# A change to a kernel

A Trainium2 kernel in Tile for eight cores. Each change is traced through the code before it is run; then its result is given, and at the end why.

## The inputs

From the reference program:

~~~python
kernel_name = 'mk_seq_preln_d1_jaxref_r8_322291'
~~~

The reference program's inputs, by name, type and shape, before any split over the cores:

~~~text
L0_attn_x: bfloat16 [16, 512, 128]
L0_attn_Wq: bfloat16 [128, 128]
L0_attn_bq: bfloat16 [128]
L0_attn_Wk: bfloat16 [128, 128]
L0_attn_bk: bfloat16 [128]
L0_attn_Wv: bfloat16 [128, 128]
L0_attn_bv: bfloat16 [128]
L0_attn_Wo: bfloat16 [128, 128]
L0_attn_bo: bfloat16 [128]
L0_attn_relative_k: bfloat16 [255, 8]
L0_attn_relative_v: bfloat16 [255, 8]
L0_ffn_router_w: bfloat16 [128, 8]
L0_ffn_router_b: bfloat16 [8]
L0_ffn_w1: bfloat16 [8, 128, 256]
L0_ffn_b1: bfloat16 [8, 256]
L0_ffn_w2: bfloat16 [8, 256, 128]
L0_ffn_b2: bfloat16 [8, 128]
L0_ffn_sw1: bfloat16 [2, 128, 256]
L0_ffn_sb1: bfloat16 [2, 256]
L0_ffn_sw2: bfloat16 [2, 256, 128]
L0_ffn_sb2: bfloat16 [2, 128]
~~~

## The kernel

This version passes the check below.

~~~python
import math
import concourse.bass as bass
from concourse import mybir
from concourse.masks import make_identity
BF = mybir.dt.bfloat16
F32 = mybir.dt.float32
ACT = mybir.ActivationFunctionType
ALU = mybir.AluOpType
AX = mybir.AxisListType
ENG = mybir.EngineType
OFF = 505
UW = 1024
KW = 890
SCALE = 1.0 / math.sqrt(8.0)
def input_shard_spec():
    return {"L0_attn_x": ("core_a", None, None)}
def lstat(li):
    return 8 * (li // 2) + li % 2
def kernel(tc, ins, outs):
    nc = tc.nc
    PE, DVE, SC, PL, SP = nc.tensor, nc.vector, nc.scalar, nc.gpsimd, nc.sync
    out = outs[0]
    x = ins["L0_attn_x"]
    pid = nc.partition_id()
    q = pid % 4
    from contextlib import ExitStack
    es = ExitStack()
    with es:
        cst = es.enter_context(tc.sbuf_pool(name="cst", bufs=1))
        dram = es.enter_context(tc.tile_pool(name="dram", bufs=1, space=bass.MemoryType.DRAM))
        apool = es.enter_context(tc.sbuf_pool(name="apool", bufs=8))
        fes = ExitStack()
        fr = fes.enter_context(tc.sbuf_pool(name="fr", bufs=1))
        es.enter_context(tc.manual_schedule(engines={ENG.PE, ENG.Activation, ENG.DVE, ENG.Pool}))
        def mm(o, l, r, start, stop=True):
            return PE.matmul(o, l, r, start=start, stop=stop, skip_group_check=True)
        rk, rv = ins["L0_attn_relative_k"], ins["L0_attn_relative_v"]
        xt = fr.tile([128, 4, 8, 128], BF, name="xt")
        xv = x.rearrange("b (c p) d -> c p b d", p=128)
        wnat = fr.tile([128, 4, 128], BF, name="wnat")
        brow = cst.tile([1, 128], BF, name="brow")
        rkn = fr.tile([128, 2, 8], BF, name="rkn")
        def row(n):
            return ins[n].rearrange("(o d) -> o d", o=1)
        SP.dma_start(out=xt[:, 0], in_=xv[0])
        SC.dma_start(out=rkn[:, 0, :], in_=rk[0:128, :])
        SC.dma_start(out=rkn[0:127, 1, :], in_=rk[128:255, :])
        SP.dma_start(out=wnat[:, 0, :], in_=ins["L0_attn_Wk"][:, :])
        SP.dma_start(out=wnat[:, 1, :], in_=ins["L0_attn_Wq"][:, :])
        SP.dma_start(out=brow[0:1, :], in_=row("L0_attn_bq"))
        for c in range(1, 4):
            SP.dma_start(out=xt[:, c], in_=xv[c])
        SP.dma_start(out=wnat[:, 2, :], in_=ins["L0_attn_Wv"][:, :])
        SP.dma_start(out=wnat[:, 3, :], in_=ins["L0_attn_Wo"][:, :])
        QL = cst.tile([128, 3, 8, 8, 8, 4], BF, name="QL")
        ones = cst.tile([128, 8], BF, name="ones")
        DVE.memset(ones[:], 1.0)
        warm = cst.tile([128, 8], F32, name="warm")
        SC.activation(warm[:], ones[:], ACT.Exp)
        neghalf = cst.tile([128, 8], F32, name="neghalf")
        DVE.memset(neghalf[:], -0.5)
        euler = cst.tile([128, 8], F32, name="euler")
        DVE.memset(euler[:], math.e)
        ident = cst.tile([128, 128], BF, name="ident")
        make_identity(nc, ident[:])
        for c in range(2):
            DVE.memset(QL[:, c].rearrange("p l k b i -> p (l k b i)"), 0.0)
        extv = dram.tile([1024, 9], BF, name="extv")
        PL.dma_start(out=extv[0:129, 0:8], in_=rv[0:1, :].broadcast_to([129, 8]))
        PL.dma_start(out=extv[129:384, 0:8], in_=rv[:, :])
        PL.dma_start(out=extv[384:639, 0:8], in_=rv[:, :])
        PL.dma_start(out=extv[639:1024, 0:8], in_=rv[254:255, :].broadcast_to([385, 8]))
        PL.dma_start(out=extv[:, 8:9].rearrange("(p s) o -> p s o", p=128), in_=ones[:].unsqueeze(2))
        wbase = 6 - 2 * q
        maskh = cst.tile([128, 8], F32, name="maskh")
        DVE.tensor_reduce(maskh[:], ident[:].rearrange("p (f k d) -> p k f d", f=2, k=8), AX.XY, ALU.add)
        maskg = cst.tile([128, 4], F32, name="maskg")
        DVE.tensor_reduce(maskg[:], ident[:].rearrange("p (j g d) -> p g j d", j=4, g=4), AX.XY, ALU.add)
        selb = cst.tile([128, 8, 128], BF, name="selb")
        def build_selb():
            idv = ident[:].rearrange("p (f b k) -> p b f k", f=2, b=8)
            for b in range(8):
                PL.tensor_copy(selb[:, b, :].rearrange("p (m d) -> p m d", d=8).rearrange("p (f k) d -> p f k d", f=2),
                               idv[:, b].unsqueeze(3).broadcast_to([128, 2, 8, 8]))
        psS = es.enter_context(tc.psum_pool(name="psS", bufs=3))
        psA = es.enter_context(tc.psum_pool(name="psA", bufs=1))
        def ps2(dt=F32, n=1024):
            return psS.tile([128, n], dt, name="S")
        flip = [0]
        def ps1(dt=F32):
            flip[0] ^= 1
            return psA.tile([128, 512 if dt is F32 else 1024], dt, name="av" if flip[0] else "ar")
        wT = cst.tile([128, 4, 128], BF, name="wT")
        wc = fr.tile([128, 3, 128], BF, name="wc")
        wnm = fr.tile([128, 3], F32, name="wnm")
        wj = fr.tile([128, 128], BF, name="wj")
        bcol = cst.tile([128, 2], F32, name="bcol")
        xn = fr.tile([128, 4, 8, 128], BF, name="xn")
        xnT = fr.tile([128, 4, 1024], BF, name="xnT")
        KT = cst.tile([128, 4, 8, 128], BF, name="KT")
        KT2 = cst.tile([128, 2, 8, 128], BF, name="KT2")
        V = cst.tile([128, 4, 8, 128], BF, name="V")
        xnTo = fr.tile([128, 4, 8, 16, 2], BF, name="xnTo")
        Qall = fr.tile([128, 4, 8, 32], BF, name="Qall")
        Qli = fr.tile([128, 3, 8, 8, 4], BF, name="Qli")
        Qd = dram.tile([3, 128, 256], BF, name="Qd")
        Qx = cst.tile([128, 8, 8, 128], BF, name="Qx")
        stt = fr.tile([128, 4, 8, 6], F32, name="stt")
        rstd1 = fr.tile([128, 4, 8], F32, name="rstd1")
        var1 = fr.tile([128, 4, 8], F32, name="var1")
        def center(i):
            SC.activation(wj[:], wnat[:, i, :], ACT.Copy, scale=-1.0 / 128, accum_out=wnm[:, i:i + 1])
            SC.activation(wc[:, i, :], wnat[:, i, :], ACT.Identity, bias=wnm[:, i:i + 1])
        def bn(c, lo, hi):
            for i in range(lo, hi):
                DVE.bn_stats(stt[:, c, i, :], xt[:, c, i, :])
        def variance(pool, st, v, n, shape):
            d = pool.tile([128, *shape], F32, name=n + "d")
            sv = pool.tile([128, *shape], F32, name=n + "s")
            at = [slice(None)] * (1 + len(shape))
            DVE.tensor_tensor(d[:], st[(*at, 1)], st[(*at, 4)], ALU.subtract)
            DVE.scalar_tensor_tensor(sv[:], st[(*at, 2)], 128e-5, st[(*at, 5)], ALU.add, ALU.add)
            DVE.scalar_tensor_tensor(d[:], d[:], 0.25, d[:], ALU.mult, ALU.mult)
            DVE.scalar_tensor_tensor(v, sv[:], 1.0 / 128, d[:], ALU.mult, ALU.add)
        def chunk_var(c):
            variance(fr, stt[:, c], var1[:, c], f"a{c}", [8])
        def chunk_rstd(c):
            PL.tensor_tensor(rstd1[:, c], var1[:, c], neghalf[:], ALU.pow)
        def scale_x(eng, c, lo, hi):
            if eng is SC:
                for i in range(lo, hi):
                    SC.activation(xn[:, c, i, :], xt[:, c, i, :], ACT.Copy, scale=rstd1[:, c, i:i + 1])
            else:
                eng.tensor_tensor(xn[:, c, lo:hi, :], xt[:, c, lo:hi, :], rstd1[:, c, lo:hi].unsqueeze(2).broadcast_to([128, hi - lo, 128]), ALU.mult)
        def trans(c, hf, ev):
            p = ps1(BF)
            for i in range(4):
                PE.transpose(p[:, 128 * i:128 * i + 128], xn[:, c, 4 * hf + i, :], ident[:])
            ev(xnT[:, c, 512 * hf:512 * hf + 512], p[:, 0:512])
        def own(c):
            DVE.tensor_copy(xnTo[:, c].unsqueeze(3), xnT[:, c].rearrange("p (b i q e) -> p b i q e", b=8, i=16, q=4)[:, :, :, bass.ds(q, 1), :])
        def qproj(c):
            p = ps1()
            mm(p[:, 0:256], wT[:, 1, :], xnTo[:, c].rearrange("p b i e -> p (b i e)"), True)
            DVE.tensor_scalar(Qall[:, c].rearrange("p b l -> p (b l)"), p[:, 0:256], bcol[:, 0:1], None, ALU.add)
        def kproj(c, hf, ev):
            p = ps1()
            mm(p[:, 0:512], wT[:, 0, :], xnT[:, c, 512 * hf:512 * hf + 512], True)
            ev(KT[:, c, 4 * hf:4 * hf + 4, :].rearrange("p b r -> p (b r)"), p[:, 0:512])
        def kt2(c):
            DVE.tensor_scalar(KT2[:, c - 2].rearrange("p b r -> p (b r)"), KT[:, c].rearrange("p b r -> p (b r)"), bcol[:, 1:2], None, ALU.add)
        def qx(eng, c, lo, hi):
            for k in range(lo, hi):
                if eng is SC:
                    SC.activation(Qx[:, k, :, 32 * c:32 * c + 32], Qall[:, c], ACT.Copy, scale=maskh[:, k:k + 1])
                else:
                    eng.tensor_scalar(Qx[:, k, :, 32 * c:32 * c + 32], Qall[:, c], maskh[:, k:k + 1], None, ALU.mult)
        def rowpos(l):
            return 16 * (l // 2) + 8 * (1 - l % 2)
        def ql(c):
            PL.tensor_copy(Qli[:, c - 1], Qall[:, c].rearrange("p b (i l) -> p l b i", l=8))
            SP.dma_start(out=Qd[c - 1], in_=Qli[:, c - 1].rearrange("p l b i -> p (l b i)"))
            qv = Qd[c - 1].rearrange("(f k d) (l m) -> f l d k m", f=2, k=8, l=8)
            for l in range(8):
                for f in range(2):
                    SP.dma_start(out=QL[64 * f + rowpos(l):64 * f + rowpos(l) + 8, c - 1, l].rearrange("p k b i -> p k (b i)"), in_=qv[f, l])
        def chunk_v(c, hf):
            p = ps1()
            for i in range(4):
                mm(p[:, 128 * i:128 * i + 128], xnT[:, c, 512 * hf + 128 * i:512 * hf + 128 * i + 128], wT[:, 2, :], i == 0)
            DVE.tensor_tensor(V[:, c, 4 * hf:4 * hf + 4, :], p[:, 0:512].rearrange("p (t d) -> p t d", d=128),
                              bvb[:].unsqueeze(1).broadcast_to([128, 4, 128]), ALU.add)
        RkW = fr.tile([128, 1024], BF, name="RkW")
        RkT = cst.tile([128, 1024], BF, name="RkT")
        RkS = cst.tile([128, 1024], BF, name="RkS")
        extkr = fr.tile([128, 2, 16, 8], BF, name="extkr")
        kd = dram.tile([8, 1024], BF, name="kd")
        DVE.tensor_copy(extkr[:, 0], rkn[:, 0, :].unsqueeze(1).broadcast_to([128, 16, 8]))
        DVE.tensor_copy(extkr[0:127, 1], rkn[0:127, 1, :].unsqueeze(1).broadcast_to([127, 16, 8]))
        cp = DVE.tensor_copy
        prk = ps1(BF)
        PE.transpose(prk[:, 0:128], extkr[:, 0].rearrange("p h d -> p (h d)"), ident[:])
        PE.transpose(prk[:, 128:255], extkr[0:127, 1].rearrange("p h d -> p (h d)"), ident[0:127, 0:127])
        center(0)
        center(1)
        bn(0, 0, 8)
        chunk_var(0)
        chunk_rstd(0)
        DVE.tensor_copy(RkW[:, 384:639], prk[:, 0:255])
        PL.tensor_copy(RkW[:, 129:384], RkW[:, 384:639])
        PL.tensor_copy(RkW[:, 0:129], RkW[:, 384:385].broadcast_to([128, 129]))
        PL.tensor_copy(RkW[:, 639:1024], RkW[:, 638:639].broadcast_to([128, 385]))
        pw = ps1(BF)
        for i in range(2):
            PE.transpose(pw[:, 128 * i:128 * i + 128], wc[:, i, :], ident[:])
        PE.transpose(pw[:, 256:257], brow[:], ident[0:1, 0:1])
        DVE.tensor_scalar(wT[:, 0, :], pw[:, 0:128], SCALE, None, ALU.mult)
        DVE.tensor_copy(wT[:, 1, :], pw[:, 128:256])
        DVE.tensor_copy(bcol[:, 0:1], pw[:, 256:257])
        bn(1, 0, 6)
        scale_x(DVE, 0, 0, 6)
        scale_x(SC, 0, 6, 8)
        DVE.tensor_copy(bcol[:, 1:2], RkW[:, 638:639])
        trans(0, 0, cp)
        trans(0, 1, SC.copy)
        bn(1, 6, 8)
        chunk_var(1)
        chunk_rstd(1)
        DVE.tensor_copy(RkT[:, 0:1018], RkW[:, bass.ds(wbase, 1018)])
        own(0)
        bn(2, 0, 2)
        qproj(0)
        kproj(0, 0, SC.copy)
        kproj(0, 1, SC.copy)
        qx(DVE, 0, 0, 6)
        qx(SC, 0, 6, 8)
        PL.memset(QL[:, 2].rearrange("p l k b i -> p (l k b i)"), 0.0)
        SP.dma_start(out=kd[:, :], in_=RkW[0:8, :])
        for lh in range(4):
            ksrc = kd[:, bass.ds(wbase + (24 - 8 * lh), 993)]
            for f in range(2):
                SP.dma_start(out=RkS[64 * f + 16 * lh:64 * f + 16 * lh + 16, 25:1017],
                             in_=bass.AP(ksrc.tensor, ksrc.offset, [[1, 2], [1024, 8], [1, 992]]))
        bvb = cst.tile([128, 128], BF, name="bvb")
        SP.dma_start(out=bvb[:], in_=row("L0_attn_bv").broadcast_to([128, 128]))
        RV = cst.tile([128, KW, 9], BF, name="RV")
        vsrc = extv[bass.ds(wbase, KW + 127), :]
        SP.dma_start(out=RV[:].rearrange("p k d -> p (k d)"), in_=bass.AP(vsrc.tensor, vsrc.offset, [[9, 128], [1, KW * 9]]))
        def late_loads():
            bob = cst.tile([128, 128], BF, name="bob")
            SP.dma_start(out=bob[:], in_=row("L0_attn_bo").broadcast_to([128, 128]))
            xo = fr.tile([128, 4, 256], BF, name="xo")
            xov = x.rearrange("b (lb i q e) d -> lb b i q (e d)", lb=4, q=4, e=2)
            for lb in range(4):
                SP.dma_start(out=xo[:, lb, :].rearrange("p (o f) -> p o f", o=1), in_=xov[lb][:, :, bass.ds(q, 1), :])
            return bob, xo
        w1 = cst.tile([128, 10, 256], BF, name="w1")
        w2 = cst.tile([128, 10, 2, 128], BF, name="w2")
        rw = cst.tile([128, 8], BF, name="rw")
        rbb = cst.tile([128, 8], BF, name="rbb")
        b1n = cst.tile([20, 128], BF, name="b1n")
        b2n = cst.tile([10, 128], BF, name="b2n")
        def ffn_loads():
            SP.dma_start(out=w1[:, 0:2, :], in_=ins["L0_ffn_sw1"].rearrange("e d h -> d e h"))
            SP.dma_start(out=w2[:, 0:2], in_=ins["L0_ffn_sw2"].rearrange("e (c h) d -> h e c d", c=2))
            SP.dma_start(out=w1[:, 2:10, :], in_=ins["L0_ffn_w1"].rearrange("e d h -> d e h"))
            SP.dma_start(out=w2[:, 2:10], in_=ins["L0_ffn_w2"].rearrange("e (c h) d -> h e c d", c=2))
            SP.dma_start(out=rw[:], in_=ins["L0_ffn_router_w"][:, :])
            SP.dma_start(out=rbb[:], in_=row("L0_ffn_router_b").broadcast_to([128, 8]))
            SP.dma_start(out=b1n[0:4, :], in_=ins["L0_ffn_sb1"].rearrange("e (c h) -> (e c) h", c=2))
            SP.dma_start(out=b1n[4:20, :], in_=ins["L0_ffn_b1"].rearrange("e (c h) -> (e c) h", c=2))
            SP.dma_start(out=b2n[0:8, :], in_=ins["L0_ffn_b2"][:, :])
            SP.dma_start(out=b2n[8:10, :], in_=ins["L0_ffn_sb2"][:, :])
        xres = cst.tile([128, 4, 2, 128], F32, name="xres")
        ocs = [cst.tile([128, 8, 32], F32, name=f"oc{i}") for i in range(2)]
        ocn = cst.tile([128, 4, 2, 8, 16], BF, name="ocn")
        R = cst.tile([128, 128], F32, name="R")
        Rb = cst.tile([128, 128], BF, name="Rb")
        orel = cst.tile([128, 8, 32], BF, name="orel")
        OT = cst.tile([32, 8, 2, 8, 8], BF, name="OT")
        Ats = {}
        AVt = {}
        def pair(lb, c, s):
            if (lb, c) not in Ats:
                At = apool.tile([128, 32, 128], BF, name="At")
                Ats[(lb, c)] = At
            A = Ats[(lb, c)]
            lh, bq = s // 2, s % 2
            skip = 128 * c - (128 * lb + 64 * lh + 63) >= 127
            li0 = 32 * lb + 16 * lh
            S = psS.tile([128, 2, 512], F32, name="S")
            Sv = S[:].rearrange("p f (l b k) -> p f b l k", l=16, b=4)
            for b4 in range(4):
                b = 4 * bq + b4
                for f in range(2):
                    lo = 64 * f
                    kk = (KT2[lo:lo + 64, c - 2, b, :] if skip else KT[lo:lo + 64, c, b, :])
                    mm(Sv[:, f, b4], kk, Qx[lo:lo + 64, :, b, li0:li0 + 16].rearrange("p k l -> p l k"), b4 == 0)
            if not skip and lb == 0:
                for l in range(16):
                    u0 = 128 * c - lstat(li0 + l) + OFF
                    for f in range(2):
                        lo = 64 * f
                        mm(S[:, f, 32 * l:32 * l + 32], RkT[lo:lo + 64, u0:u0 + 128],
                           Qx[lo:lo + 64, :, 4 * bq:4 * bq + 4, li0 + l].rearrange("p k b -> p b k"), False)
            elif not skip:
                for g in range(2):
                    I = li0 // 8 + g
                    u0 = 128 * c - 32 * I + OFF
                    for f in range(2):
                        lo = 64 * f
                        mm(S[:, f, 256 * g:256 * g + 256], RkS[lo:lo + 64, u0:u0 + 128],
                           QL[lo:lo + 64, I // 4 - 1, :, :, 4 * bq:4 * bq + 4, I % 4].rearrange("p l k b -> p l b k"), False)
            SC.activation(A[:, 16 * lh:16 * lh + 16, :].rearrange("p l (f b m) -> p f l b m", f=2, b=2)[:, :, :, bq, :],
                          S[:].rearrange("p f (l m) -> p f l m", l=16), ACT.Exp)
        def av_part(lb, bq, c, alt=False):
            if c == 0:
                AVt[bq] = psS.tile([128, 4, 32, 4], F32, name="S") if alt else psA.tile([128, 4, 32, 4], F32, name="av")
            av = AVt[bq]
            A = Ats[(lb, c)][:].rearrange("p l (f b k) -> p f b l k", f=2, b=8)
            for b4 in range(4):
                b = 4 * bq + b4
                for j in range(4):
                    mm(av[32 * j:32 * j + 32, b4], V[:, c, b, 32 * j:32 * j + 32],
                       A[:, j // 2, b, :, 4 * (j % 2):4 * (j % 2) + 4], b4 == 0 and c == 0)
            if c == 3:
                o = ocs[lb % 2][:, 4 * bq:4 * bq + 4, :]
                DVE.tensor_scalar(o, av[:, :, :, 0], maskg[:, 0:1], None, ALU.mult)
                for g in range(1, 4):
                    DVE.scalar_tensor_tensor(o, av[:, :, :, g], maskg[:, g:g + 1], o, ALU.mult, ALU.add)
        def ar_part(lb, c, h):
            if c == 0 and h == 0:
                AVt["ar"] = psA.tile([128, 32, 9], F32, name="ar")
            ar = AVt["ar"]
            for l in range(16 * h, 16 * h + 16):
                kk = 128 * c - lstat(32 * lb + l) + OFF
                mm(ar[:, l, :], Ats[(lb, c)][:, l, :], RV[:, kk, :], l == 0 and c == 0)
            if c == 3 and h == 1:
                sl = slice(32 * lb, 32 * lb + 32)
                DVE.reciprocal(R[:, sl], ar[:, :, 8])
                DVE.tensor_tensor(orel[:].rearrange("p d l -> p l d"), ar[:, :, 0:8],
                                  R[:, sl].unsqueeze(2).broadcast_to([128, 32, 8]), ALU.mult)
                DVE.tensor_copy(Rb[:, sl], R[:, sl])
        def t1_part(lb, alt=False):
            t1 = (psS.tile([128, 2048], BF, name="S")[0:32, 0:1024].rearrange("p (d f b k) -> p d f b k", d=8, f=2, b=8) if alt
                  else psA.tile([32, 8, 2, 8, 8], BF, name="ar"))
            for d in range(8):
                PE.transpose(t1[:, d].rearrange("p f b k -> p (f b k)"), orel[:, d, :], ident[:])
            for f in range(2):
                DVE.tensor_copy(OT[:, :, f].rearrange("p b k d -> p d b k"), t1[:, :, f])
        def t2_part(lb, alt=False):
            sl = slice(32 * lb, 32 * lb + 32)
            oc = ocs[lb % 2]
            t2 = psS.tile([128, 1024], F32, name="S") if alt else psA.tile([128, 512], F32, name="ar")
            rel = t2[:, 256:384].bitcast(BF)
            for b in range(8):
                mm(t2[:, 32 * b:32 * b + 32], selb[:, b, :], Rb[:, sl], b == 0)
            for b in range(8):
                PE.transpose(rel[:, 32 * b:32 * b + 32], OT[:, b].rearrange("p f k d -> p (f k d)"), ident[0:32, 0:32])
            DVE.tensor_tensor(oc[:], oc[:], t2[:, 0:256].rearrange("p (b l) -> p b l", b=8), ALU.mult)
            DVE.tensor_tensor(ocn[:, lb].rearrange("p e b i -> p b i e"), oc[:].rearrange("p b (i e) -> p b i e", e=2),
                              rel.rearrange("p (b i e) -> p b i e", b=8, e=2), ALU.add)
        def vproj(c):
            chunk_v(c, 0)
            chunk_v(c, 1)
        def wv2():
            p = ps1(BF)
            PE.transpose(p[:, 0:128], wc[:, 2, :], ident[:])
            PE.transpose(p[:, 128:256], wnat[:, 3, :], ident[:])
            DVE.tensor_copy(wT[:, 2:4, :].rearrange("p a b -> p (a b)"), p[:, 0:256])
        hold = {}
        def xo_load():
            hold["bob"], hold["xo"] = late_loads()
        def residual():
            PL.tensor_tensor(xres[:], hold["xo"][:].rearrange("p b (e d) -> p b e d", e=2),
                             hold["bob"][:].unsqueeze(1).unsqueeze(1).broadcast_to([128, 4, 2, 128]), ALU.add)
            PL.tensor_scalar(w2[:, 0:2], w2[:, 0:2], 0.5, None, ALU.mult)
        def norm_x(c):
            scale_x(DVE, c, 0, 6)
            scale_x(PL, c, 6, 8)
        b1T = cst.tile([128, 20], F32, name="b1T")
        def bias1():
            p = ps1(BF)
            PE.transpose(p[:, 0:20], b1n[:], ident[0:20, 0:20])
            DVE.tensor_copy(b1T[:], p[:, 0:20])
        L = {}
        def open_late():
            fes.close()
            lt = es.enter_context(tc.sbuf_pool(name="lt", bufs=1, reuse_waits="tile"))
            L["hpool"] = es.enter_context(tc.sbuf_pool(name="hpool", bufs=6, reuse_waits="tile"))
            for n, sh, dt in (("x1", [4, 2, 128], F32), ("xn2", [8, 128], BF), ("xn2T", [8, 128], BF), ("comb", [8, 8], F32), ("combb", [8, 8], BF),
                              ("st2", [8, 6], F32), ("v2", [8], F32), ("m2", [8], F32), ("g", [8, 8], F32), ("m8", [8, 8], F32), ("sel", [8, 8], F32),
                              ("pr", [2, 8], F32), ("dif", [8], F32), ("vd", [8], F32), ("vs", [8], F32)):
                L[n] = lt.tile([128, *sh], dt, name=n)
            L["cT"] = lt.tile([10, 1024], BF, name="cT")
            PL.memset(L["cT"][:], 0.5)
            L["osb"] = [lt.tile([128, 2, 2, 128], BF, name=f"osb{i}") for i in range(2)]
            L["every"] = [lt.tile([128, 8, 512], BF, name=f"every{i}") for i in range(2)]
        def post1(lb):
            x1, st2, v2, m2, d, sv = L["x1"], L["st2"], L["v2"], L["m2"], L["vd"], L["vs"]
            p = ps2()
            for e in range(2):
                mm(p[:, 128 * e:128 * e + 128], ocn[:, lb, e].rearrange("p b i -> p (b i)"), wT[:, 3, :], e == 0)
            DVE.tensor_tensor(x1[:, lb], p[:, 0:256].rearrange("p (e d) -> p e d", e=2), xres[:, lb], ALU.add)
            t = slice(2 * lb, 2 * lb + 2)
            for e in range(2):
                DVE.bn_stats(st2[:, 2 * lb + e, :], x1[:, lb, e, :])
            DVE.tensor_tensor(d[:, t], st2[:, t, 1], st2[:, t, 4], ALU.subtract)
            DVE.scalar_tensor_tensor(sv[:, t], st2[:, t, 2], 128e-5, st2[:, t, 5], ALU.add, ALU.add)
            DVE.scalar_tensor_tensor(d[:, t], d[:, t], 0.25, d[:, t], ALU.mult, ALU.mult)
            DVE.scalar_tensor_tensor(v2[:, t], sv[:, t], 1.0 / 128, d[:, t], ALU.mult, ALU.add)
            PL.tensor_tensor(v2[:, t], v2[:, t], neghalf[:, 0:2], ALU.pow)
            DVE.tensor_tensor(m2[:, t], st2[:, t, 1], st2[:, t, 4], ALU.add)
            DVE.tensor_scalar_mul(m2[:, t], m2[:, t], 0.5)
        def post2(lb):
            x1, xn2, xn2T, v2, m2 = L["x1"], L["xn2"], L["xn2T"], L["v2"], L["m2"]
            for e in range(2):
                i = 2 * lb + e
                DVE.tensor_scalar(xn2[:, i, :], x1[:, lb, e, :], m2[:, i:i + 1], v2[:, i:i + 1], ALU.subtract, ALU.mult)
            p = ps2(BF, 2048)
            for e in range(2):
                PE.transpose(p[:, 128 * e:128 * e + 128], xn2[:, 2 * lb + e, :], ident[:])
            DVE.tensor_copy(xn2T[:, 2 * lb:2 * lb + 2, :].rearrange("p t d -> p (t d)"), p[:, 0:256])
        def post3(lb):
            g, m8, dif = L["g"], L["m8"], L["dif"]
            t = slice(2 * lb, 2 * lb + 2)
            p = ps2()
            for e in range(2):
                mm(p[:, 8 * e:8 * e + 8], L["xn2T"][:, 2 * lb + e, :], rw[:], e == 0)
            DVE.tensor_tensor(g[:, t], p[:, 0:16].rearrange("p (t e) -> p t e", t=2), rbb[:].unsqueeze(1).broadcast_to([128, 2, 8]), ALU.add)
            for e in range(2):
                DVE.max(m8[:, 2 * lb + e, :], g[:, 2 * lb + e, :])
            DVE.tensor_tensor(dif[:, t], m8[:, t, 1], m8[:, t, 0], ALU.subtract)
            PL.tensor_tensor(dif[:, t], euler[:, 0:2], dif[:, t], ALU.pow)
        def post4(lb):
            g, m8, dif, pr, sel, comb, combb = L["g"], L["m8"], L["dif"], L["pr"], L["sel"], L["comb"], L["combb"]
            t = slice(2 * lb, 2 * lb + 2)
            bc = [128, 2, 8]
            DVE.tensor_scalar(pr[:, 0, t], dif[:, t], 1.0, None, ALU.add)
            DVE.tensor_tensor(sel[:, t], g[:, t], m8[:, t, 0:1].broadcast_to(bc), ALU.is_ge)
            DVE.reciprocal(pr[:, 0, t], pr[:, 0, t])
            DVE.tensor_tensor(comb[:, t], g[:, t], m8[:, t, 1:2].broadcast_to(bc), ALU.is_ge)
            DVE.tensor_tensor(pr[:, 1, t], pr[:, 0, t], dif[:, t], ALU.mult)
            DVE.tensor_tensor(pr[:, 0, t], pr[:, 0, t], pr[:, 1, t], ALU.subtract)
            DVE.tensor_tensor(comb[:, t], comb[:, t], pr[:, 1, t].unsqueeze(2).broadcast_to(bc), ALU.mult)
            DVE.tensor_tensor(sel[:, t], sel[:, t], pr[:, 0, t].unsqueeze(2).broadcast_to(bc), ALU.mult)
            DVE.tensor_tensor(comb[:, t], comb[:, t], sel[:, t], ALU.add)
            DVE.tensor_copy(combb[:, t], comb[:, t])
            p = ps2(BF, 2048)
            for e in range(2):
                PE.transpose(p[0:8, 128 * e:128 * e + 128], combb[:, 2 * lb + e, :], ident[:])
            DVE.tensor_copy(L["cT"][0:8, 256 * lb:256 * lb + 256], p[0:8, 0:256])
        hs = {}
        def ffn_h(hf, e):
            p = psS.tile([128, 2, 512], F32, name="S")
            h = L["hpool"].tile([128, 2, 512], BF, name="h")
            for c in range(2):
                mm(p[:, c, :], w1[:, e, 128 * c:128 * c + 128], L["xn2T"][:, 4 * hf:4 * hf + 4, :].rearrange("p t d -> p (t d)"), True)
            for c in range(2):
                SC.activation(h[:, c, :], p[:, c, :], ACT.Gelu, bias=b1T[:, 2 * e + c:2 * e + c + 1])
            hs[(hf, e)] = h
        ys = {}
        def ffn_y(hf, e):
            h = hs.pop((hf, e))
            x1, comb = L["x1"], L["comb"]
            if e != 1:
                ys[0] = psA.tile([128, 512], F32, name="av" if e % 2 == 0 else "ar")
            y = ys[0]
            for t in range(4):
                for c in range(2):
                    mm(y[:, 128 * t:128 * t + 128], h[:, c, 128 * t:128 * t + 128], w2[:, e, c, :], t == 0 and c == 0 and e != 1)
                if e == 1:
                    tt = 4 * hf + t
                    mm(y[:, 128 * t:128 * t + 128], L["cT"][:, 128 * tt:128 * tt + 128], b2n[:], False)
            a = x1[:, 2 * hf:2 * hf + 2]
            if e == 1:
                DVE.tensor_tensor(a, a, y[:].rearrange("p (b e d) -> p b e d", b=2, e=2), ALU.add)
            elif e > 1:
                for t in range(4):
                    ai = x1[:, 2 * hf + t // 2, t % 2, :]
                    o = ai if e < 9 else L["osb"][hf][:, t // 2, t % 2, :]
                    DVE.scalar_tensor_tensor(o, y[:, 128 * t:128 * t + 128], comb[:, 4 * hf + t, e - 2:e - 1], ai, ALU.mult, ALU.add)
        ov = out.rearrange("(h b) (hf lb i q e) d -> hf h lb b i q (e d)", h=2, hf=2, lb=2, q=4, e=2)
        def gather(hf):
            every, osb = L["every"][hf], L["osb"][hf]
            with tc.collective(replica_groups=[list(range(8))], shared_outs=[every[:]], sems=1) as cc:
                (recv,) = cc.sems
                cc.remote_dma_broadcast_einops(every[:], osb[:].rearrange("p b e d -> p (b e d)"), remote_sem=recv, repeat="R p f -> S p R f")
                cc.wait_inc(recv, 16, acquire=[every[:]])
            for h in range(2):
                for lb in range(2):
                    SP.dma_start(out=ov[hf, h, lb], in_=every[:, 4 * h:4 * h + 4, 256 * lb:256 * lb + 256])
        def av(lb, bq, *cs):
            for c in cs:
                av_part(lb, bq, c)
        def ar(lb, *us):
            for u in us:
                ar_part(lb, u // 2, u % 2)
        def P0(*ns):
            for n in ns:
                pair(0, n // 4, n % 4)
        P0(0, 1)
        norm_x(1)
        bn(2, 2, 6)
        P0(2)
        trans(1, 0, cp)
        trans(1, 1, cp)
        bn(2, 6, 8)
        chunk_var(2)
        chunk_rstd(2)
        kproj(1, 0, cp)
        kproj(1, 1, cp)
        P0(3, 4)
        own(1)
        bn(3, 0, 4)
        qproj(1)
        ql(1)
        norm_x(2)
        bn(3, 4, 8)
        P0(5)
        trans(2, 0, cp)
        trans(2, 1, cp)
        chunk_var(3)
        chunk_rstd(3)
        P0(6)
        kproj(2, 0, cp)
        kproj(2, 1, cp)
        kt2(2)
        own(2)
        P0(7)
        qproj(2)
        P0(8)
        norm_x(3)
        ql(2)
        P0(9)
        trans(3, 0, cp)
        trans(3, 1, cp)
        P0(10)
        kproj(3, 0, cp)
        kproj(3, 1, cp)
        kt2(3)
        center(2)
        own(3)
        P0(11)
        qproj(3)
        qx(DVE, 1, 0, 8)
        wv2()
        ql(3)
        P0(12)
        build_selb()
        vproj(0)
        P0(13)
        vproj(1)
        xo_load()
        ffn_loads()
        P0(14, 15)
        vproj(2)
        vproj(3)
        for c in (2, 3):
            qx(PL, c, 0, 8)
        residual()
        bias1()
        def P(lb, j):
            for n in (2 * j, 2 * j + 1):
                if lb < 3:
                    pair(lb, n // 4, n % 4)
                else:
                    pair(lb, (n % 8) // 2, 2 * (n % 2) + n // 8)
        P(1, 0)
        av(0, 0, 0, 1)
        P(1, 1)
        av(0, 0, 2, 3)
        P(1, 2)
        ar(0, 0, 1)
        P(1, 3)
        av(0, 1, 0, 1)
        P(1, 4)
        av(0, 1, 2, 3)
        P(1, 5)
        ar(0, 2, 3)
        P(1, 6)
        ar(0, 4, 5)
        P(1, 7)
        ar(0, 6, 7)
        open_late()
        P(2, 0)
        av(1, 0, 0, 1)
        t1_part(0)
        P(2, 1)
        av(1, 0, 2, 3)
        t2_part(0)
        P(2, 2)
        ar(1, 0, 1)
        post1(0)
        P(2, 3)
        av(1, 1, 0, 1)
        post2(0)
        P(2, 4)
        av(1, 1, 2, 3)
        post3(0)
        P(2, 5)
        ar(1, 2, 3)
        P(2, 6)
        ar(1, 4, 5)
        post4(0)
        P(2, 7)
        ar(1, 6, 7)
        P(3, 0)
        av(2, 0, 0, 1)
        t1_part(1)
        P(3, 1)
        av(2, 0, 2, 3)
        t2_part(1)
        P(3, 2)
        ar(2, 0, 1, 2)
        post1(1)
        P(3, 3)
        av(2, 1, 0, 1, 2, 3)
        ar(2, 3)
        post2(1)
        P(3, 4)
        ar(2, 4, 5, 6, 7)
        post3(1)
        P(3, 5)
        av(3, 0, 0, 1, 2, 3)
        t1_part(2, alt=True)
        P(3, 6)
        ar(3, 0, 1, 2, 3)
        post4(1)
        P(3, 7)
        t2_part(2, alt=True)
        ar(3, 4, 5)
        av(3, 1, 0, 1, 2)
        SC.activation(warm[:], ones[:], ACT.Gelu)
        ffn_h(0, 0)
        ffn_h(0, 1)
        ar(3, 6, 7)
        av(3, 1, 3)
        post1(2)
        ffn_h(0, 2)
        t1_part(3, alt=True)
        ffn_y(0, 0)
        ffn_y(0, 1)
        post2(2)
        ffn_h(0, 3)
        t2_part(3, alt=True)
        ffn_y(0, 2)
        post1(3)
        ffn_h(0, 4)
        post3(2)
        ffn_y(0, 3)
        post2(3)
        ffn_h(0, 5)
        post4(2)
        ffn_y(0, 4)
        post3(3)
        ffn_h(0, 6)
        ffn_y(0, 5)
        post4(3)
        seq = [(0, e) for e in range(6, 10)] + [(1, e) for e in range(10)]
        for a, b in zip(seq, seq[1:]):
            ffn_h(*b)
            ffn_y(*a)
            if a == (0, 9):
                gather(0)
        ffn_y(*seq[-1])
        gather(1)
~~~

## The check

Each version is built for the chip and then run in the instruction-level simulator with its race detector on. The run must end, and the outputs must be finite and agree with the reference within bounds. A version can fail by a data race, a semaphore race, a deadlock, NaN or inf, wrong values, a read of memory that it has not written, or a refusal by the build. The simulator fills memory that was never written with NaN and refuses most reads of bytes that still belong to an earlier tile. Tile gives a tile its slot at its first write; tiles of one tag take their slots in the order in which the code first writes them, while other ready work may be reordered; a deadlock over slots is found when the kernel is built.

## Change 1, to the kernel above

~~~diff
--- before.py
+++ after.py
@@ -42,7 +42,8 @@
         rkn = fr.tile([128, 2, 8], BF, name="rkn")
         def row(n):
             return ins[n].rearrange("(o d) -> o d", o=1)
-        SP.dma_start(out=xt[:, 0], in_=xv[0])
+        for hf in range(2):
+            SP.dma_start(out=xt[:, 0, 4 * hf:4 * hf + 4], in_=xv[0, :, 4 * hf:4 * hf + 4])
         SC.dma_start(out=rkn[:, 0, :], in_=rk[0:128, :])
         SC.dma_start(out=rkn[0:127, 1, :], in_=rk[128:255, :])
         SP.dma_start(out=wnat[:, 0, :], in_=ins["L0_attn_Wk"][:, :])
@@ -65,6 +66,11 @@
         make_identity(nc, ident[:])
         for c in range(2):
             DVE.memset(QL[:, c].rearrange("p l k b i -> p (l k b i)"), 0.0)
+        wbase = 6 - 2 * q
+        early = cst.tile([128, 4], BF, name="early")
+        ql0 = QL[:, 0].rearrange("p l k b i -> p (l k b i)")
+        DVE.tensor_copy(early[:, 0:1], ql0[:, bass.ds(wbase, 1)])
+        DVE.tensor_copy(early[:, 1:2], ql0[:, bass.ds(q, 1)])
         extv = dram.tile([1024, 9], BF, name="extv")
         PL.dma_start(out=extv[0:129, 0:8], in_=rv[0:1, :].broadcast_to([129, 8]))
         PL.dma_start(out=extv[129:384, 0:8], in_=rv[:, :])
@@ -122,10 +128,9 @@
             DVE.scalar_tensor_tensor(sv[:], st[(*at, 2)], 128e-5, st[(*at, 5)], ALU.add, ALU.add)
             DVE.scalar_tensor_tensor(d[:], d[:], 0.25, d[:], ALU.mult, ALU.mult)
             DVE.scalar_tensor_tensor(v, sv[:], 1.0 / 128, d[:], ALU.mult, ALU.add)
-        def chunk_var(c):
-            variance(fr, stt[:, c], var1[:, c], f"a{c}", [8])
-        def chunk_rstd(c):
-            PL.tensor_tensor(rstd1[:, c], var1[:, c], neghalf[:], ALU.pow)
+        def chunk_var(c, lo=0, hi=8):
+            variance(fr, stt[:, c, lo:hi], var1[:, c, lo:hi], f"a{c}{lo}", [hi - lo])
+            PL.tensor_tensor(rstd1[:, c, lo:hi], var1[:, c, lo:hi], neghalf[:, lo:hi], ALU.pow)
         def scale_x(eng, c, lo, hi):
             if eng is SC:
                 for i in range(lo, hi):
@@ -183,9 +188,10 @@
         PE.transpose(prk[:, 128:255], extkr[0:127, 1].rearrange("p h d -> p (h d)"), ident[0:127, 0:127])
         center(0)
         center(1)
-        bn(0, 0, 8)
-        chunk_var(0)
-        chunk_rstd(0)
+        bn(0, 0, 4)
+        chunk_var(0, 0, 4)
+        bn(0, 4, 8)
+        chunk_var(0, 4, 8)
         DVE.tensor_copy(RkW[:, 384:639], prk[:, 0:255])
         PL.tensor_copy(RkW[:, 129:384], RkW[:, 384:639])
         PL.tensor_copy(RkW[:, 0:129], RkW[:, 384:385].broadcast_to([128, 129]))
@@ -194,26 +200,25 @@
         for i in range(2):
             PE.transpose(pw[:, 128 * i:128 * i + 128], wc[:, i, :], ident[:])
         PE.transpose(pw[:, 256:257], brow[:], ident[0:1, 0:1])
+        scale_x(DVE, 0, 0, 4)
         DVE.tensor_scalar(wT[:, 0, :], pw[:, 0:128], SCALE, None, ALU.mult)
         DVE.tensor_copy(wT[:, 1, :], pw[:, 128:256])
         DVE.tensor_copy(bcol[:, 0:1], pw[:, 256:257])
-        bn(1, 0, 6)
-        scale_x(DVE, 0, 0, 6)
+        scale_x(DVE, 0, 4, 6)
         scale_x(SC, 0, 6, 8)
-        DVE.tensor_copy(bcol[:, 1:2], RkW[:, 638:639])
         trans(0, 0, cp)
         trans(0, 1, SC.copy)
-        bn(1, 6, 8)
+        bn(1, 0, 3)
+        DVE.tensor_copy(bcol[:, 1:2], RkW[:, 638:639])
+        own(0)
+        kproj(0, 0, SC.copy)
+        qproj(0)
+        DVE.tensor_copy(RkT[:, 0:1018], RkW[:, bass.ds(wbase, 1018)])
+        qx(DVE, 0, 0, 5)
+        qx(SC, 0, 5, 8)
+        kproj(0, 1, SC.copy)
+        bn(1, 3, 8)
         chunk_var(1)
-        chunk_rstd(1)
-        DVE.tensor_copy(RkT[:, 0:1018], RkW[:, bass.ds(wbase, 1018)])
-        own(0)
-        bn(2, 0, 2)
-        qproj(0)
-        kproj(0, 0, SC.copy)
-        kproj(0, 1, SC.copy)
-        qx(DVE, 0, 0, 6)
-        qx(SC, 0, 6, 8)
         PL.memset(QL[:, 2].rearrange("p l k b i -> p (l k b i)"), 0.0)
         SP.dma_start(out=kd[:, :], in_=RkW[0:8, :])
         for lh in range(4):
@@ -240,6 +245,10 @@
         rbb = cst.tile([128, 8], BF, name="rbb")
         b1n = cst.tile([20, 128], BF, name="b1n")
         b2n = cst.tile([10, 128], BF, name="b2n")
+        SP.dma_start(out=b1n[0:4, :], in_=ins["L0_ffn_sb1"].rearrange("e (c h) -> (e c) h", c=2))
+        SP.dma_start(out=b1n[4:20, :], in_=ins["L0_ffn_b1"].rearrange("e (c h) -> (e c) h", c=2))
+        SP.dma_start(out=b2n[0:8, :], in_=ins["L0_ffn_b2"][:, :])
+        SP.dma_start(out=b2n[8:10, :], in_=ins["L0_ffn_sb2"][:, :])
         def ffn_loads():
             SP.dma_start(out=w1[:, 0:2, :], in_=ins["L0_ffn_sw1"].rearrange("e d h -> d e h"))
             SP.dma_start(out=w2[:, 0:2], in_=ins["L0_ffn_sw2"].rearrange("e (c h) d -> h e c d", c=2))
@@ -247,10 +256,6 @@
             SP.dma_start(out=w2[:, 2:10], in_=ins["L0_ffn_w2"].rearrange("e (c h) d -> h e c d", c=2))
             SP.dma_start(out=rw[:], in_=ins["L0_ffn_router_w"][:, :])
             SP.dma_start(out=rbb[:], in_=row("L0_ffn_router_b").broadcast_to([128, 8]))
-            SP.dma_start(out=b1n[0:4, :], in_=ins["L0_ffn_sb1"].rearrange("e (c h) -> (e c) h", c=2))
-            SP.dma_start(out=b1n[4:20, :], in_=ins["L0_ffn_b1"].rearrange("e (c h) -> (e c) h", c=2))
-            SP.dma_start(out=b2n[0:8, :], in_=ins["L0_ffn_b2"][:, :])
-            SP.dma_start(out=b2n[8:10, :], in_=ins["L0_ffn_sb2"][:, :])
         xres = cst.tile([128, 4, 2, 128], F32, name="xres")
         ocs = [cst.tile([128, 8, 32], F32, name=f"oc{i}") for i in range(2)]
         ocn = cst.tile([128, 4, 2, 8, 16], BF, name="ocn")
@@ -367,7 +372,7 @@
         def open_late():
             fes.close()
             lt = es.enter_context(tc.sbuf_pool(name="lt", bufs=1, reuse_waits="tile"))
-            L["hpool"] = es.enter_context(tc.sbuf_pool(name="hpool", bufs=6, reuse_waits="tile"))
+            L["hpool"] = es.enter_context(tc.sbuf_pool(name="hpool", bufs=7, reuse_waits="tile"))
             for n, sh, dt in (("x1", [4, 2, 128], F32), ("xn2", [8, 128], BF), ("xn2T", [8, 128], BF), ("comb", [8, 8], F32), ("combb", [8, 8], BF),
                               ("st2", [8, 6], F32), ("v2", [8], F32), ("m2", [8], F32), ("g", [8, 8], F32), ("m8", [8, 8], F32), ("sel", [8, 8], F32),
                               ("pr", [2, 8], F32), ("dif", [8], F32), ("vd", [8], F32), ("vs", [8], F32)):
@@ -392,15 +397,16 @@
             PL.tensor_tensor(v2[:, t], v2[:, t], neghalf[:, 0:2], ALU.pow)
             DVE.tensor_tensor(m2[:, t], st2[:, t, 1], st2[:, t, 4], ALU.add)
             DVE.tensor_scalar_mul(m2[:, t], m2[:, t], 0.5)
-        def post2(lb):
-            x1, xn2, xn2T, v2, m2 = L["x1"], L["xn2"], L["xn2T"], L["v2"], L["m2"]
+        def post2d(lb):
+            x1, xn2, v2, m2 = L["x1"], L["xn2"], L["v2"], L["m2"]
             for e in range(2):
                 i = 2 * lb + e
                 DVE.tensor_scalar(xn2[:, i, :], x1[:, lb, e, :], m2[:, i:i + 1], v2[:, i:i + 1], ALU.subtract, ALU.mult)
+        def post2t(lb):
             p = ps2(BF, 2048)
             for e in range(2):
-                PE.transpose(p[:, 128 * e:128 * e + 128], xn2[:, 2 * lb + e, :], ident[:])
-            DVE.tensor_copy(xn2T[:, 2 * lb:2 * lb + 2, :].rearrange("p t d -> p (t d)"), p[:, 0:256])
+                PE.transpose(p[:, 128 * e:128 * e + 128], L["xn2"][:, 2 * lb + e, :], ident[:])
+            DVE.tensor_copy(L["xn2T"][:, 2 * lb:2 * lb + 2, :].rearrange("p t d -> p (t d)"), p[:, 0:256])
         def post3(lb):
             g, m8, dif = L["g"], L["m8"], L["dif"]
             t = slice(2 * lb, 2 * lb + 2)
@@ -412,7 +418,7 @@
                 DVE.max(m8[:, 2 * lb + e, :], g[:, 2 * lb + e, :])
             DVE.tensor_tensor(dif[:, t], m8[:, t, 1], m8[:, t, 0], ALU.subtract)
             PL.tensor_tensor(dif[:, t], euler[:, 0:2], dif[:, t], ALU.pow)
-        def post4(lb):
+        def post4d(lb):
             g, m8, dif, pr, sel, comb, combb = L["g"], L["m8"], L["dif"], L["pr"], L["sel"], L["comb"], L["combb"]
             t = slice(2 * lb, 2 * lb + 2)
             bc = [128, 2, 8]
@@ -426,9 +432,10 @@
             DVE.tensor_tensor(sel[:, t], sel[:, t], pr[:, 0, t].unsqueeze(2).broadcast_to(bc), ALU.mult)
             DVE.tensor_tensor(comb[:, t], comb[:, t], sel[:, t], ALU.add)
             DVE.tensor_copy(combb[:, t], comb[:, t])
+        def post4t(lb):
             p = ps2(BF, 2048)
             for e in range(2):
-                PE.transpose(p[0:8, 128 * e:128 * e + 128], combb[:, 2 * lb + e, :], ident[:])
+                PE.transpose(p[0:8, 128 * e:128 * e + 128], L["combb"][:, 2 * lb + e, :], ident[:])
             DVE.tensor_copy(L["cT"][0:8, 256 * lb:256 * lb + 256], p[0:8, 0:256])
         hs = {}
         def ffn_h(hf, e):
@@ -479,67 +486,65 @@
         def P0(*ns):
             for n in ns:
                 pair(0, n // 4, n % 4)
-        P0(0, 1)
+        bn(2, 0, 4)
+        P0(0)
         norm_x(1)
-        bn(2, 2, 6)
-        P0(2)
         trans(1, 0, cp)
         trans(1, 1, cp)
-        bn(2, 6, 8)
+        P0(1)
+        bn(2, 4, 8)
         chunk_var(2)
-        chunk_rstd(2)
         kproj(1, 0, cp)
+        P0(2)
         kproj(1, 1, cp)
-        P0(3, 4)
         own(1)
-        bn(3, 0, 4)
+        P0(3)
         qproj(1)
         ql(1)
+        bn(3, 0, 4)
         norm_x(2)
-        bn(3, 4, 8)
-        P0(5)
+        P0(4)
         trans(2, 0, cp)
         trans(2, 1, cp)
+        bn(3, 4, 8)
         chunk_var(3)
-        chunk_rstd(3)
+        P0(5)
+        kproj(2, 0, cp)
         P0(6)
-        kproj(2, 0, cp)
         kproj(2, 1, cp)
         kt2(2)
         own(2)
         P0(7)
-        qproj(2)
-        P0(8)
         norm_x(3)
-        ql(2)
-        P0(9)
         trans(3, 0, cp)
         trans(3, 1, cp)
-        P0(10)
+        P0(8)
+        qproj(2)
+        ql(2)
         kproj(3, 0, cp)
         kproj(3, 1, cp)
         kt2(3)
+        P0(9)
+        own(3)
         center(2)
-        own(3)
-        P0(11)
+        P0(10)
         qproj(3)
         qx(DVE, 1, 0, 8)
+        ql(3)
+        P0(11)
         wv2()
-        ql(3)
         P0(12)
         build_selb()
         vproj(0)
         P0(13)
-        vproj(1)
         xo_load()
         ffn_loads()
-        P0(14, 15)
-        vproj(2)
-        vproj(3)
+        P0(14)
+        vproj(1)
+        P0(15)
         for c in (2, 3):
             qx(PL, c, 0, 8)
         residual()
-        bias1()
         def P(lb, j):
             for n in (2 * j, 2 * j + 1):
                 if lb < 3:
@@ -547,8 +552,11 @@
                 else:
                     pair(lb, (n % 8) // 2, 2 * (n % 2) + n // 8)
         P(1, 0)
+        vproj(2)
         av(0, 0, 0, 1)
         P(1, 1)
+        vproj(3)
+        bias1()
         av(0, 0, 2, 3)
         P(1, 2)
         ar(0, 0, 1)
@@ -568,80 +576,100 @@
         t1_part(0)
         P(2, 1)
         av(1, 0, 2, 3)
+        P(2, 2)
         t2_part(0)
-        P(2, 2)
+        av(1, 1, 0, 1)
+        P(2, 3)
+        av(1, 1, 2, 3)
+        P(2, 4)
         ar(1, 0, 1)
         post1(0)
-        P(2, 3)
-        av(1, 1, 0, 1)
-        post2(0)
-        P(2, 4)
-        av(1, 1, 2, 3)
-        post3(0)
         P(2, 5)
         ar(1, 2, 3)
+        post2d(0)
         P(2, 6)
+        post2t(0)
         ar(1, 4, 5)
-        post4(0)
         P(2, 7)
+        post3(0)
         ar(1, 6, 7)
         P(3, 0)
         av(2, 0, 0, 1)
         t1_part(1)
+        post4d(0)
         P(3, 1)
+        t2_part(1)
         av(2, 0, 2, 3)
-        t2_part(1)
         P(3, 2)
-        ar(2, 0, 1, 2)
+        post4t(0)
+        av(2, 1, 0, 1)
+        ar(2, 0)
+        P(3, 3)
         post1(1)
-        P(3, 3)
-        av(2, 1, 0, 1, 2, 3)
-        ar(2, 3)
-        post2(1)
+        av(2, 1, 2, 3)
+        ar(2, 1, 2)
         P(3, 4)
-        ar(2, 4, 5, 6, 7)
+        ar(2, 3, 4, 5)
+        post2d(1)
+        P(3, 5)
+        post2t(1)
+        av(3, 0, 0, 1)
+        ar(2, 6, 7)
+        P(3, 6)
         post3(1)
-        P(3, 5)
-        av(3, 0, 0, 1, 2, 3)
+        av(3, 0, 2, 3)
+        ar(3, 0, 1)
+        P(3, 7)
         t1_part(2, alt=True)
-        P(3, 6)
-        ar(3, 0, 1, 2, 3)
-        post4(1)
-        P(3, 7)
-        t2_part(2, alt=True)
-        ar(3, 4, 5)
+        post4d(1)
+        ar(3, 2, 3, 4)
         av(3, 1, 0, 1, 2)
         SC.activation(warm[:], ones[:], ACT.Gelu)
         ffn_h(0, 0)
         ffn_h(0, 1)
-        ar(3, 6, 7)
+        ar(3, 5, 6, 7)
         av(3, 1, 3)
-        post1(2)
+        t2_part(2, alt=True)
         ffn_h(0, 2)
         t1_part(3, alt=True)
+        post4t(1)
+        post1(2)
+        ffn_h(0, 3)
         ffn_y(0, 0)
+        t2_part(3, alt=True)
+        ffn_h(0, 4)
+        post2d(2)
+        post1(3)
         ffn_y(0, 1)
-        post2(2)
-        ffn_h(0, 3)
-        t2_part(3, alt=True)
+        post2t(2)
+        ffn_h(0, 5)
+        post2d(3)
         ffn_y(0, 2)
-        post1(3)
-        ffn_h(0, 4)
         post3(2)
+        ffn_h(0, 6)
+        post2t(3)
         ffn_y(0, 3)
-        post2(3)
-        ffn_h(0, 5)
-        post4(2)
+        post4d(2)
+        post3(3)
+        ffn_h(0, 7)
         ffn_y(0, 4)
-        post3(3)
-        ffn_h(0, 6)
+        post4d(3)
+        ffn_h(0, 8)
+        post4t(2)
         ffn_y(0, 5)
-        post4(3)
-        seq = [(0, e) for e in range(6, 10)] + [(1, e) for e in range(10)]
-        for a, b in zip(seq, seq[1:]):
-            ffn_h(*b)
-            ffn_y(*a)
-            if a == (0, 9):
-                gather(0)
-        ffn_y(*seq[-1])
+        post4t(3)
+        ffn_h(0, 9)
+        ffn_y(0, 6)
+        ffn_h(1, 0)
+        ffn_y(0, 7)
+        ffn_h(1, 1)
+        ffn_y(0, 8)
+        ffn_h(1, 2)
+        ffn_y(0, 9)
+        gather(0)
+        ffn_h(1, 3)
+        for e in range(10):
+            ffn_y(1, e)
+            if e + 4 < 10:
+                ffn_h(1, e + 4)
         gather(1)
~~~

### Trace

1. The diff, hunk by hunk.
- The load of `xt[:, 0]` is split into two DMAs over `b`.
- New `cst` tile `early`, with two register-offset reads of `QL[:, 0]`.
- `chunk_var(c, lo, hi)` absorbs `chunk_rstd`; temporaries are named `a{c}{lo}`.
- Prologue: `bn`, `scale_x`, `own`, `kproj`, `qproj` and `qx` for chunks 0 and 1 are reordered.
- The `b1n` and `b2n` loads move from `ffn_loads` to just after the tiles.
- `hpool` goes from 6 to 7 bufs.
- `post2` is split into `post2d`/`post2t`, and `post4` into `post4d`/`post4t`.
- The P0 phase is reordered. `vproj(2)`, `vproj(3)` and `bias1()` move into the lb=1 phase, among `av(0, ...)`. These touch the psA tags `av` and `ar`, one buffer each.
- Phases lb=2 and lb=3 and the FFN tail are reordered: tags `S`, `av`, `ar`, `h`.

2. Split load. `xv` is ordered c, p, b, d, so `xv[0, :, 4 * hf:4 * hf + 4]` is [128, 4, 128], matching `xt[:, 0, 4 * hf:4 * hf + 4]`. With hf = 0 and 1 it covers b 0..7. Closed.

3. `early`. Both halves of `QL` read here were memset by DVE: `for c in range(2): DVE.memset(QL[:, c]...)`. `wbase` is 0, 2, 4 or 6 and `q` is 0..3, all inside 2048 columns. Nothing reads `early`. It is an SBUF bf16 copy on DVE, with both operands starting at partition 0. Closed.

4. Variance split. `stt[:, c, lo:hi]` is [128, n, 6], the temporaries are [128, n], and `neghalf[:, lo:hi]` has n columns. The names `a00`, `a04`, `a10`, `a20`, `a30` are distinct. Coverage: chunk 0 is 0-4 and 4-8; chunk 1 is `bn(1, 0, 3)` and `bn(1, 3, 8)`; chunks 2 and 3 are 0-4 and 4-8, each complete before its `chunk_var`. Every `norm_x(c)` follows its `chunk_var(c)`, which now issues the Pool `pow`. Closed.

5. Does the prologue starve a psA tag? `ps1` flips first, so odd calls are `av` and even calls `ar`: prk 1, pw 2, trans(0,·) 3 and 4, kproj(0,0) 5, qproj(0) 6, kproj(0,1) 7. Call 7 needs call 5 evacuated by `SC.copy`. On ScalarE that copy sits before `qx(SC, 0, 5, 8)`, which needs only `Qall` from call 6. No cycle.

6. P0 reads. `pair(0, c, s)` for c=1 starts at `P0(4)`, after `kproj(1, 1, cp)`. For c=2 the skip test gives 256-63=193 and 256-127=129, both at least 127, so `KT2` is read; `kt2(2)` precedes `P0(7)`. For c=3, `kt2(3)` precedes `P0(9)`. `center(2)` precedes `wv2()`, which precedes `vproj(0)`. Closed.

7. The moved `vproj` calls. The new order is:
`P(1, 0)`, `vproj(2)`, `av(0, 0, 0, 1)`, `P(1, 1)`, `vproj(3)`, `bias1()`, `av(0, 0, 2, 3)`.
Does `vproj(3)` need a psA slot while the `av` accumulator is open? The `ps1` count continues: trans(1,·) 8, 9; kproj(1,·) 10, 11; qproj(1) 12; trans(2,·) 13, 14; kproj(2,·) 15, 16; trans(3,·) 17, 18; qproj(2) 19; kproj(3,·) 20, 21; qproj(3) 22; wv2 23; vproj(0) 24, 25; vproj(1) 26, 27; vproj(2) 28, 29; vproj(3) 30, 31; bias1 32. Call 31, `chunk_v(3, 1)`, is odd and therefore `av`. The parity hardly matters: two successive `ps1` calls always take one tile of each tag.

8. Who holds `av` then? In `av_part(0, 0, 0)` the line `AVt[bq] = ... psA.tile([128, 4, 32, 4], F32, name="av")` takes the tile, and PE writes it for c=0 and c=1. The tile is still used by the matmuls of c=2 and c=3 and by the DVE reads under `if c == 3:`. All of these come from `av(0, 0, 2, 3)`, after `vproj(3)`.

9. Could the two `av` tiles be in different slots? `psA` has `bufs=1`. psS takes 3 tiles of 4 KiB per partition, 6 banks; `av` and `ar` take one 2 KiB bank each. The Trainium skill's PSUM page gives 8 banks per partition, so all are used and there is no second `av` bank.

10. Following it through. The first write of tile 31 is a PE matmul in `chunk_v(3, 1)`; it waits for the release of `AVt[0]`. That release waits for the DVE mask reads, which wait for the PE matmuls of c=2 and c=3. PE is in `manual_schedule`, so those stand behind the blocked matmul. Could a reorder help? No: `av_part(0, 0, 3)` reads `V[:, 3, b, ...]`, and b=4*bq+b4 is only 0..3 here.

11. Correction to step 10's last point: b=0..3 is written by `chunk_v(3, 0)` (call 30, `ar`), not by call 31, so the data dependence alone does not close the cycle. What closes it is PE's written order under `manual_schedule`, and also that `av` tiles are first written in code order with the earlier one not released. In written order PE reaches call 31 before c=2, so the cycle is: call 31 waits for release of `AVt[0]`, the release waits for c=3, and c=3 is behind call 31 on PE.

12. Was the earlier order free of this? There `vproj(2)`, `vproj(3)` and `bias1()` all finished before `av(0, 0, 0, 1)`, so no `ps1` ran inside an open `av` group. The removed placement was what kept the tag free.

13. Remaining places, briefly. `ar` in lb=2: `t1_part(0)`, `t2_part(0)`, then `ar(1, 0, 1)`; the earlier tile is finished each time. `t2_part(1)` precedes `ar(2, 0)`. `ocs[0]` is rewritten by `av(2, 0, 2, 3)` after `t2_part(0)`, and `ocs[1]` by lb=3 after `t2_part(1)`. `OT` is rewritten by `t1_part(3)` after `t2_part(2)`.

14. Tail: at most 4 `h` tiles are live (0..3 before `ffn_y(0, 0)`; later each step takes one and frees one), under 7. `post4t(1)` precedes `ffn_y(0, 1)`, and `post2t(3)` precedes `ffn_h(1, 0)`. `post4t(3)` precedes `ffn_y(1, 1)`. The `b1n` and `b2n` loads precede `bias1` and the `b2n` matmul.

15. Space: `cst` is about 95.9 KB, `apool` 65,536 bytes, and the late pools about 44.6 KB with 7 h buffers. The total is about 206,000 of the roughly 212,992 usable bytes that the SBUF page gives, over 6 KB free. Closed.

16. Weighing. One fault was found, and it is certain: the second `ps1` of `vproj(3)` asks for the single `av` bank inside the accumulation group opened by `av(0, 0, 0, 1)`, whose closing matmuls are behind it on PE. No schedule that keeps the written PE order escapes. The forecast is a slot deadlock, found while the kernel is built.

Verdict before the run: it deadlocks (chance of passing: 3 in 100).

### Result

The version deadlocked.

~~~text
concourse.bass_interp.DeadlockException: Deadlock detected!
Tile av_1078 (needed by I-1079, InstMatmult from kernel.py::36) is waiting for a slot of tag 'av' (without tag= or offset=, a tile's tag is its name) of pool 'psA' (bufs=1); all of that tag's slots are held by av_1011.
If the tiles on a line above must be live at the same time, raise bufs= for their tag or give some of them another tag.
Core 0, ins I-1080, InstMatmult from kernel.py::36 deadlocked waiting for instruction I-1079, InstMatmult from kernel.py::36 to start in instruction I-1080
Core 0, ins I-1081, InstMatmult from kernel.py::36 deadlocked waiting for instruction I-1079, InstMatmult from kernel.py::36 to start in instruction I-1081
Core 0, ins I-1083, InstTensorTensor from kernel.py::176 deadlocked waiting for instruction I-1081, InstMatmult from kernel.py::36 to complete in instruction I-1083
Core 0, ins I-1083, InstTensorTensor from kernel.py::176 deadlocked waiting for instruction I-1080, InstMatmult from kernel.py::36 to complete in instruction I-1083
Core 0, ins I-1083, InstTensorTensor from kernel.py::176 deadlocked waiting for instruction I-1079, InstMatmult from /o
~~~

## Trying a fix

Steps 10 and 11 found it. Counting instructions, av_1011 is AVt[0], opened by av(0, 0, 0, 1); av_1078, first written by I-1079, belongs to chunk_v(3, 1) in the moved vproj(3). The single av bank must see its group finished, or not yet opened, when vproj(3) runs.

~~~diff
--- before.py
+++ after.py
@@ -554,8 +554,8 @@
         P(1, 0)
         vproj(2)
-        av(0, 0, 0, 1)
         P(1, 1)
         vproj(3)
         bias1()
+        av(0, 0, 0, 1)
         av(0, 0, 2, 3)
         P(1, 2)
~~~

Every ps1 call now precedes the first accumulator tile, and vproj stays spread over the lb=1 phase. The group then runs c=0 to c=3 without another av or ar request inside it. Later av and ar tiles each close before their tag is asked for again, and h needs at most 4 of 7 buffers. No space is added. The remaining risk is a fault in the reordered tail that the deadlock hid. Chance of passing: 90 in 100.

The patched version passed the check.

The run confirms that the deadlock is gone and that the reordered tail passes; the patched version was not run on a chip. The patch cures the fault for the check. It gives up the placing of `av(0, 0, 0, 1)` before `P(1, 1)`. Another order, not run, would leave that call where it was and move `vproj(3)` up beside `vproj(2)`; `bias1()`, call 32, takes `ar`, which is free there. Of "finished, or not yet opened", the first is closed to `vproj(3)`: the group's c=3 matmuls read blocks it writes.

## Why change 1 failed

Two things decide the case: the tag has one slot, and PE, under `manual_schedule`, keeps the written order, so a tile of the same tag requested inside an open group waits for matmuls written behind its own first write. The slot count comes from `psA` and the order from the code. In the starting kernel all four `vproj` calls and `bias1()` stood before the first `av`, which protected these lines.

On a chip. The build stops while the instructions are being ordered, so no program exists and nothing reaches a chip.

The trace in hindsight. The forecast was right. Steps 7, 8, 9 and 11 decided it, and the message confirms the tag, the pool and `bufs=1`.

Step 10 is false where it answers "Could a reorder help? No:" from the reads of `V`: those blocks, b = 0..3 of chunk 3, are written by call 30 on `ar`, not by call 31, so that dependence does not close the cycle. Step 11 says so and puts PE order in its place. Step 3 has a harmless slip: `early` reads only `QL[:, 0]`, not both of the blocks that DVE clears, and its closure stands.

Recounted and sound: the parity of calls 1 to 32, the eight PSUM banks and at most 4 live `h` tiles. The patched version's pass agrees with the other closures. No second fault showed.

To carry over. When a block that allocates tiles is moved between two calls that share one accumulation tile, work out which tag each allocation gets and whether that tag has a free slot. If it has none, see whether any instruction that the held tile's release depends on, directly or through other engines, stands behind the new tile's first write on a manually ordered engine.
